# A change to a kernel

A Trainium2 kernel in Tile for eight cores. Each change is traced through the code before it is run; then its result is given, and at the end why.

## The inputs

From the reference program:

~~~python
kernel_name = 'mk_prb_d1_jaxref_r2_cb913a'
_drawn_inputs = setup_float32
def setup_float32(seed: int=0):
    np.random.seed(seed)
    _w = jnp.asarray
    def _L0_attn_setup():
        import jax, jax.numpy as jnp
        import numpy as np
        D_EMB = 512
        D_ATTN = 512
        NUM_HEADS = 16
        HEAD_DIM = D_ATTN // NUM_HEADS
        SEQ = 1024
        BS = 2
        key = jax.random.key(0)
        ks = jax.random.split(key, 6)
        s = 1.0 / np.sqrt(D_EMB)
        return {'x': jax.random.normal(ks[0], (BS, SEQ, D_EMB), dtype=jnp.float32), 'W_q': jax.random.uniform(ks[1], (D_ATTN, D_EMB), jnp.float32, -s, s), 'W_k': jax.random.uniform(ks[2], (D_ATTN, D_EMB), jnp.float32, -s, s), 'W_v': jax.random.uniform(ks[3], (D_ATTN, D_EMB), jnp.float32, -s, s), 'W_o': jax.random.uniform(ks[4], (D_ATTN, D_ATTN), jnp.float32, -s, s), 'b_o': jax.random.uniform(ks[5], (D_ATTN,), jnp.float32, -s, s)}
    _L0_attn_in = _L0_attn_setup()
    def _L0_ffn_setup():
        import jax, jax.numpy as jnp
        import numpy as np
        DIM = 512
        def _reference_tuple_inner(x, W_r, W_k, W_v, mu_r, mu_k):
            B, T, C = x.shape
            x_prev = jnp.concatenate([jnp.zeros((B, 1, C), x.dtype), x[:, :-1, :]], axis=1)
            xr = mu_r * x + (1.0 - mu_r) * x_prev
            xk = mu_k * x + (1.0 - mu_k) * x_prev
            r = jax.nn.sigmoid(jnp.einsum('btc,dc->btd', xr, W_r))
            k = jnp.einsum('btc,dc->btd', xk, W_k)
            k_act = jnp.square(jax.nn.relu(k))
            out = r * jnp.einsum('btc,dc->btd', k_act, W_v)
            new_state = x[:, -1, :]
            return (out, new_state)
        key = jax.random.key(0)
        ks = jax.random.split(key, 6)
        B, T, C = (8, 1024, DIM)
        x = jax.random.normal(ks[0], (B, T, C), dtype=jnp.float32)
        s = 1.0 / np.sqrt(C)
        W_r = jax.random.uniform(ks[1], (C, C), jnp.float32, -s, s)
        W_k = jax.random.uniform(ks[2], (C, C), jnp.float32, -s, s)
        W_v = jax.random.uniform(ks[3], (C, C), jnp.float32, -s, s)
        mu_r = jax.random.uniform(ks[4], (C,), jnp.float32)
        mu_k = jax.random.uniform(ks[5], (C,), jnp.float32)
        return {'x': x, 'W_r': W_r, 'W_k': W_k, 'W_v': W_v, 'mu_r': mu_r, 'mu_k': mu_k}
    _L0_ffn_in = _L0_ffn_setup()
    _d = {'L0_attn_x': _L0_attn_in['x'], 'L0_attn_W_q': _L0_attn_in['W_q'], 'L0_attn_W_k': _L0_attn_in['W_k'], 'L0_attn_W_v': _L0_attn_in['W_v'], 'L0_attn_W_o': _L0_attn_in['W_o'], 'L0_attn_b_o': _L0_attn_in['b_o'], 'L0_ffn_W_r': _L0_ffn_in['W_r'], 'L0_ffn_W_k': _L0_ffn_in['W_k'], 'L0_ffn_W_v': _L0_ffn_in['W_v'], 'L0_ffn_mu_r': _L0_ffn_in['mu_r'], 'L0_ffn_mu_k': _L0_ffn_in['mu_k']}
    _x0 = _d['L0_attn_x']
    _d['L0_attn_x'] = jax.random.normal(jax.random.fold_in(jax.random.key(0), 1), (4, 2048, 512), dtype=_x0.dtype)
    del _x0
    return _d
def setup_float32(seed=0):
    import zlib
    import numpy as np
    out = dict(_drawn_inputs(seed))
    spreads = {}
    factors = {'L0_attn_W_q': 6.755, 'L0_attn_W_k': 6.449, 'L0_ffn_W_r': 3.158, 'L0_ffn_mu_r': 6.455}
    for name, (base, spread) in spreads.items():
        noise = np.random.default_rng([zlib.crc32(name.encode()), seed]).standard_normal(out[name].shape)
        drawn = base * np.exp(spread * noise) if base else spread * noise
        out[name] = jnp.asarray(drawn.astype(out[name].dtype))
    for name, factor in factors.items():
        out[name] = (out[name] * factor).astype(out[name].dtype)
    return out
def setup_inputs():
    return {k: jnp.asarray(v).astype(jnp.bfloat16) for k, v in setup_float32(0).items()}
~~~

## The kernel

This version passes the check below. Parts that the changes do not touch are left out, as marked.

~~~python
import types
import numpy as np
import ml_dtypes
import concourse.bass as bass
from concourse import mybir
from concourse.libnrt import PhysicalAddress, get_dma_mask_from_physical, logical_to_physical_core_id
from concourse.kernels.custom_comms.operand import DstId, remote_transfer
BF = mybir.dt.bfloat16
F32 = mybir.dt.float32
I32 = mybir.dt.int32
OP = mybir.AluOpType
ACTF = mybir.ActivationFunctionType
SCALE = float(1.0 / np.sqrt(32.0))
SHIFT = 45.0
def input_shard_spec():
    return {}
def bits(mask):
    return [e for e in range(16) if mask >> e & 1]
def kernel(tc, ins, outs):
    nc = tc.nc
    x, out = ins["L0_attn_x"], outs[0]
    xf = x[:, :, :].rearrange("b t c -> (b t) c")
# ... lines 23 to 25 left out
    half = pid % 2
    ident_d = nc.inline_tensor(np.eye(128, dtype=ml_dtypes.bfloat16), name="ident_d")
    km = np.zeros((128, 2), np.float32)
    for p in range(128):
        km[p, (p // 32) % 2] = 1.0
    km_d = nc.inline_tensor(km, name="km_d")
    mm = np.zeros((128, 512), np.float32)
    for p in range(128):
        mm[p, 384 + p + 1:] = -1e9
    mm_d = nc.inline_tensor(mm, name="mm_d")
    tm = np.where(np.arange(128)[:, None] > np.arange(128)[None, :], -1e9, 0.0).astype(ml_dtypes.bfloat16)
    hm = np.zeros((128, 2, 2, 128), ml_dtypes.bfloat16)
    for r in range(128):
        for z in range(2):
# ... lines 40 to 44 left out
    with contextlib.ExitStack() as st:
        sb = st.enter_context(tc.sbuf_pool(name="sb", bufs=1))
        wk = st.enter_context(tc.sbuf_pool(name="wk", bufs=2))
        pp = st.enter_context(tc.sbuf_pool(name="pp", bufs=6))
        wn = st.enter_context(tc.sbuf_pool(name="wn", bufs=3))
        ps_s = st.enter_context(tc.psum_pool(name="ps_s", bufs=2))
        ps_a = st.enter_context(tc.psum_pool(name="ps_a", bufs=1))
        ps_m = st.enter_context(tc.psum_pool(name="ps_m", bufs=2))
        def T(shape, dt, name):
            return sb.tile(shape, dt, name=name)
        ET = mybir.EngineType
# ... lines 56 to 60 left out
        QT = T([128, 2, 2048], BF, "QT")
        KV2 = [T([128, 2, 2048], BF, "KA"), T([128, 2, 2048], BF, "KB")]
        V = T([128, 16, 8, 33], BF, "V")
        wcols = lambda n: 512 if n in "orkv" else 256
        WT = {n: T([128, 4, wcols(n)], BF, "wt" + n) for n in "QKVorkv"}
        mur = T([128, 2, 4], BF, "mu")
# ... lines 67 to 73 left out
        LO, HI = slice(0, 64), slice(64, 128)
        ROW = [LO, HI]
        xin = {c: wk.tile([128, 4, 512], BF, name=f"xin{c}", tag="xin") for c in (1, 0, 2, 3)}
        wnat = {}
        def wload(n, name, eng, own=None):
            if own is not None:
                w = wn.tile([128, 2, 512], BF, name="wn" + n, tag="wn")
                src = ins[name][bass.ds(own * 256, 256), :]
            else:
                w = wn.tile([128, 4, 512], BF, name="wn" + n, tag="wn")
                src = ins[name][:, :]
            eng.dma_start(out=w[:], in_=src.rearrange("(n p) c -> p n c", p=128))
            wnat[n] = w
        apid = nc.scalar.partition_id()
        ahalf = apid % 2
        xr4 = lambda c: xf[bass.ds(b0 + c * 512, 512), :].rearrange("(n p) c -> p n c", p=128)
        xoff = [0, 2, 4, 6, 7]
        nc.vector.memset(zer[:], 0.0)
# ... lines 92 to 105 left out
        def load_late():
            for c in (2, 3):
                nc.sync.dma_start(out=xin[c][:], in_=xr4(c))
            for i, name in enumerate(["L0_ffn_mu_r", "L0_ffn_mu_k"]):
                nc.sync.dma_start(out=mur[:, i, :], in_=ins[name][:].rearrange("(n p) -> p n", p=128))
            nc.sync.dma_start(out=bo[:], in_=ins["L0_attn_b_o"][:].unsqueeze(0).to_broadcast([128, 512]))
            for t, (q0, n) in zip(xoff, blocks):
                nc.sync.dma_start(out=xb[:, t:t + n // 256, :], in_=xf[bass.ds(b0 + half * (n // 2) + q0, n // 2), :].rearrange("(n p) c -> p n c", p=128))
        post = []
        def misc(shape, dt=F32):
            return ps_m.tile(shape, dt, name="misc", tag="misc")
        def evac(o, i, eng=None):
            if eng == "act":
                nc.scalar.copy(out=o, in_=i)
            elif eng == "post":
                post.append(lambda: nc.scalar.copy(out=o, in_=i))
            else:
                nc.vector.tensor_copy(o, i)
        def mm(z, o, lhsT, rhs, start, stop):
            nc.tensor.matmul(o, lhsT=lhsT, rhs=rhs, start=start, stop=stop, skip_group_check=True, tile_position=(64 * z, 0))
        def big(o, lhsT, rhs, start, stop):
            nc.tensor.matmul(o, lhsT=lhsT, rhs=rhs, start=start, stop=stop, skip_group_check=True)
        def wt_units(n, eng=None):
            cols = wcols(n)
            step = 1024 // cols
            def u(k0):
                m = misc([128, step, cols], BF)
                for kk in range(step):
                    for a in range(cols // 128):
                        nc.tensor.transpose(m[:, kk, a * 128:(a + 1) * 128], wnat[n][:, a, (k0 + kk) * 128:(k0 + kk + 1) * 128], ident[:])
                evac(WT[n][:, k0:k0 + step, :], m[:], eng)
            return [lambda k0=k0: u(k0) for k0 in range(0, 4, step)]
        def prep_units(c, eng=None):
            mv = wk.tile([128, 4, 2], F32, name="mv", tag="mv")
            rs = wk.tile([128, 4], F32, name="rs", tag="rs")
            xn = wk.tile([128, 4, 512], BF, name="xn", tag="xn")
            def stats(t):
                s6 = wk.tile([128, 6], F32, name="s6", tag="s6")
                nc.vector.bn_stats(s6[:], xin[c][:, t, :])
                nc.vector.bn_aggr(mv[:, t, :], s6[:])
            def rstd():
                v = wk.tile([128, 4], F32, name="v", tag="rv")
                y = wk.tile([128, 4], F32, name="y", tag="ry")
                a = wk.tile([128, 4], F32, name="a", tag="ra")
                nc.vector.tensor_scalar(v[:], mv[:, :, 1], 1e-5, None, OP.add)
                yi, vi = y[:].bitcast(I32), v[:].bitcast(I32)
                nc.vector.tensor_scalar(yi, vi, 1, None, OP.logical_shift_right)
                nc.vector.tensor_scalar(yi, yi, -1, 0x5F3759DF, OP.mult, OP.add)
                for it in range(2):
                    nc.vector.tensor_tensor(a[:], y[:], y[:], OP.mult)
                    nc.vector.scalar_tensor_tensor(a[:], a[:], -0.5, v[:], OP.mult, OP.mult)
                    o = rs if it == 1 else y
                    nc.vector.scalar_tensor_tensor(o[:], a[:], 1.5, y[:], OP.add, OP.mult)
            def norm(t):
                nc.vector.tensor_scalar(xn[:, t, :], xin[c][:, t, :], mv[:, t, 0:1], rs[:, t:t + 1], OP.subtract, OP.mult)
            def tr(t2, engs=(None, None)):
                m = misc([128, 4, 256], BF)
                for k in range(4):
                    for tt in range(2):
                        nc.tensor.transpose(m[:, k, tt * 128:(tt + 1) * 128], xn[:, 2 * t2 + tt, k * 128:(k + 1) * 128], ident[:])
                p0 = 2 + c * 512 + t2 * 256
                for h, e in enumerate(engs):
                    evac(xnT[:, 2 * h:2 * h + 2, p0:p0 + 256], m[:, 2 * h:2 * h + 2], e)
            def proj(n, g, eng=eng):
                m = misc([128, 512])
                p0 = 2 + c * 512
                for k in range(4):
                    big(m[:], WT[n][:, k, g * 128:(g + 1) * 128], xnT[:, k, p0:p0 + 512], k == 0, k == 3)
                sl = slice(c * 512, c * 512 + 512)
                if n == "Q":
                    evac(QT[:, g, sl], m[:], eng)
                else:
                    kt = wk.tile([128, 512], BF, name="kt", tag="kt")
                    evac(kt[:], m[:], "act" if eng == "act" else None)
                    for v in range(2):
                        nc.vector.tensor_scalar(KV2[v][:, g, sl], kt[:], kmask[:, v:v + 1], None, OP.mult)
            def vproj(t2, eng=eng):
                m = misc([128, 2, 8, 32])
                for tt in range(2):
                    p0 = 2 + c * 512 + (2 * t2 + tt) * 128
                    for k in range(4):
                        big(m[:, tt].rearrange("p h d -> p (h d)"), xnT[:, k, p0:p0 + 128], WT["V"][:, k, :], tt == 0 and k == 0, k == 3)
                evac(V[:, 4 * c + 2 * t2:4 * c + 2 * t2 + 2, :, 0:32], m[:], eng)
            return types.SimpleNamespace(stats=stats, rstd=rstd, norm=norm, tr=tr, proj=proj, v=vproj)
        def max_units():
            us = []
            cn = wn.tile([128, 4, 4, 128], BF, name="cn", tag="wn")
            cm = wk.tile([128, 4, 4, 2], F32, name="cm", tag="cm", bufs=1)
            us.append(lambda: nc.gpsimd.memset(cn[:], 0.0))
            for p in range(4):
                g, v = p // 2, p % 2
                for qts in ((0, 2), (1,), (3,)):
                    def u(p=p, g=g, v=v, qts=qts):
                        b = [misc([128, 512]) for _ in range(2)]
                        o = 0
                        for qt in qts:
                            nk = (qt + 1) * 128
                            for z in range(2):
                                mm(z, b[z][:, o:o + nk], QT[ROW[z], g, qt * 128:qt * 128 + 128], KV2[v][ROW[z], g, 0:nk], o == 0, True)
                            o += nk
                        for z in range(2):
                            o = 0
                            for qt in qts:
                                nk = (qt + 1) * 128
                                j = wk.tile([128, 512], BF, name="j", tag="junk", bufs=1)
                                nc.vector.tensor_tensor_reduce(j[:, 0:nk], b[z][:, o:o + nk], cmask[:, 512 - nk:512], 1.0, -3e38, OP.add, OP.max, accum_out=cm[:, p, qt, z:z + 1])
                                o += nk
                    us.append(u)
            def u2(p0):
                for p in (p0, p0 + 1):
                    nc.vector.tensor_scalar(cn[:, p, :, 0:65:64], cm[:, p, :, :], -1.0, None, OP.mult)
                m = misc([128, 2, 4, 128], BF)
                for p in range(2):
                    for qt in range(4):
                        nc.tensor.transpose(m[:, p, qt, :], cn[:, p0 + p, qt, :], ident[:])
                evac(crow[:, p0:p0 + 2, :], m[:].rearrange("q p t r -> q p (t r)"))
            us.append(lambda: u2(0))
            us.append(lambda: u2(2))
            return us
        F_t = {}
        def ffn_units(bi):
# ... lines 227 to 229 left out
            xo = wk.tile([128, 4, 260], BF, name="xo", tag="xo")
            d = wk.tile([128, 4, 256], BF, name="d", tag="d", bufs=1)
            xx = [wk.tile([128, 4, 256], BF, name=f"xx{i}", tag=f"xx{i}") for i in range(2)]
            ka = wk.tile([128, 4, 256], BF, name="ka", tag="ka")
            th = wk.tile([128, 2, 512], F32, name="th", tag="th", bufs=1)
            Ft = wk.tile([128, 2, 512], BF, name="Ft", tag="Ft", bufs=4)
            F_t[bi] = Ft
            def load():
                nc.sync.dma_start(out=xo[:, :, 0:no + 1], in_=xnT[:, :, bass.ds(half * no + (q0 + 1), no + 1)])
            def diff(k):
                nc.gpsimd.tensor_tensor(d[:, k, 0:no], xo[:, k, 0:no], xo[:, k, 1:no + 1], OP.subtract)
            def mix(i, k):
                nc.vector.tensor_scalar(xx[i][:, k, 0:no], d[:, k, 0:no], omu[:, i, k:k + 1], None, OP.mult)
                nc.gpsimd.tensor_tensor(xx[i][:, k, 0:no], xx[i][:, k, 0:no], xo[:, k, 1:no + 1], OP.add)
            def bias(t, h):
                sl = slice(256 * h, 256 * h + 256)
                nc.gpsimd.tensor_tensor(xb[:, xoff[bi] + t, sl], xb[:, xoff[bi] + t, sl], bo[:, sl], OP.add)
            def rproj(t):
                m = misc([128, 512])
                for k in range(4):
                    big(m[:], xx[0][:, k, t * 128:(t + 1) * 128], WT["r"][:, k, :], k == 0, k == 3)
                post.append(lambda: nc.scalar.activation(th[:, t, :], m[:], ACTF.Tanh, scale=0.5))
            def kproj(h):
# ... lines 253 to 258 left out
                kr = wk.tile([128, 4, 256], BF, name="kr", tag="kr")
# ... lines 260 to 269 left out
        def consts():
            nc.vector.tensor_scalar(omu[:], mur[:], -1.0, 1.0, OP.mult, OP.add)
        CT = [wk.tile([128, 2, 2, n // 2], BF, name=f"ct{i}", tag="ct") for i, (q0, n) in enumerate(blocks)]
        CX = [T([128, 2, 2, n // 2], BF, f"cx{i}") for i, (q0, n) in enumerate(blocks)]
        OO = [wk.tile([128, n // 256, 512], BF, name=f"oo{i}", tag="oo") for i, (q0, n) in enumerate(blocks)]
        OG = [nc.dram_tensor(f"og{i}", [128, 8, n // 256, 512], BF) if i < 3 else T([128, 8, n // 256, 512], BF, f"og{i}") for i, (q0, n) in enumerate(blocks)]
        with tc.collective(replica_groups=[list(range(8))], shared_outs=[t[:] for t in CX] + [t[:, :, :, :] for t in OG], sems=10) as cc:
            sx, sg = cc.sems[:5], cc.sems[5:]
            def exch(bi):
# ... lines 279 to 288 left out
                cc.wait_inc(sx[bi], 16, acquire=[CX[bi][:]], expected_ns=1500)
            def gather(bi):
                q0, n = blocks[bi]
                for arm in tc.SwitchCoreId([mybir.EngineType.Pool, mybir.EngineType.SP], n=512):
                    ps = arm.pa.phys
                    me = arm.logical % 8
                    pd = logical_to_physical_core_id(arm.logical - me, arm.node_id_4, trn_type="TRN2")
                    sel = bits(get_dma_mask_from_physical(ps, pd))[:8]
                    cc.remote_dma(OG[bi][:, me, :, :], OO[bi][:], remote_sem=sg[bi], pid=PhysicalAddress.from_phys(pd).pnc, routing_id=arm.pa.rid, dma_engine_mask=sum(1 << e for e in sel))
                    if me == 0:
                        cc.wait_inc(sg[bi], 64, acquire=[OG[bi][:, :, :, :]])
                        ov = of.rearrange("(b r) c -> b r c", b=4)[:, q0:q0 + n, :].rearrange("b (h t p) c -> p b h t c", h=2, p=128)
                        for b in range(4):
                            nc.sync.dma_start(out=ov[:, b], in_=OG[bi][:, 2 * b:2 * b + 2, :, :])
            ctxs = {}
            def ctr(bi):
                q0, n = blocks[bi]
                nq, no = n // 128, n // 2
                ctx = ctxs[bi]
                m = misc([128, 2, 2, no], BF)
                for e in range(nq):
                    for g in range(2):
                        hf, off = divmod(e * 128, no)
                        nc.tensor.transpose(m[:, hf, g, off:off + 128], ctx[:, e, g * 128:(g + 1) * 128], ident[:])
                evac(CT[bi][:], m[:])
                exch(bi)
            def oproj(bi, t):
                m = misc([128, 512])
                for k in range(4):
                    big(m[:], CX[bi][:, k // 2, k % 2, t * 128:(t + 1) * 128], WT["o"][:, k, :], k == 0, k == 3)
                nc.vector.tensor_tensor(OO[bi][:, t, :], m[:], F_t[bi][:, t, :], OP.add)
            ck = dict(pe=0.0, act=0.0, dve=0.0, pool=0.0)
            banks = [0.0, 0.0]
            end = {}
            units = []
            LAT = 130.0
            def add(name, fn, deps=(), pe=1052.0, mode=128, chain=(), nb=1, pre=0.0):
                units.append(types.SimpleNamespace(name=name, fn=fn, deps=list(deps), pe=pe, mode=mode, chain=list(chain), nb=nb, pre=pre))
            def ready(u):
                return max([0.0] + [end[d] + l for d, l in u.deps]) if all(d in end for d, l in u.deps) else 1e18
            def issue(u):
                t0 = ck["pe"]
                u.fn()
                units.remove(u)
                t = ready(u)
                if u.pre:
                    t = ck["dve"] = max(ck["dve"], t) + u.pre
                    t += LAT
                if u.pe:
                    for _ in range(u.nb):
                        t = max(t, banks.pop(0))
                    t = max(ck["pe"], t) + u.pe + (217.0 if u.mode == 128 else 0.0)
                    ck["pe"] = t
                free = None
                for e, d in u.chain:
                    t = ck[e] = max(ck[e], t + LAT) + d
                    free = free or t + LAT
                if u.pe:
                    banks.extend([free] * u.nb)
                end[u.name] = t + LAT
                return ck["pe"] - t0
            def pick(only=None):
                for u in [u for u in units if not u.pe]:
                    e = u.chain[0][0] if u.chain else None
                    if only is not None and u.name not in only:
                        continue
                    if e is None:
                        if ready(u) <= ck["pe"]:
                            issue(u)
                    elif ck[e] <= ck["pe"] + 300.0 and ready(u) <= max(ck["pe"], ck[e]):
                        issue(u)
                for u in units:
                    if only is not None and u.name not in only:
                        continue
                    if u.pe and ready(u) <= ck["pe"] + 100.0 and max(banks[:u.nb]) <= ck["pe"] + 300.0 and (not u.pre or ck["dve"] <= ck["pe"]):
                        return u
                return None
            def force(names):
                any(n not in end for n in names) and print('DBGF', round(ck['pe']/1000,1), [n for n in names if n not in end])
                only = set(names)
                for u in reversed(units):
                    if u.name in only:
                        only.update(d for d, l in u.deps)
                while any(n not in end for n in names):
                    u = pick(only)
                    if u:
                        issue(u)
                    else:
                        ck["pe"] += 100.0
                    flush()
            def flush():
                while post:
                    post.pop(0)()
            def make_steps(bi):
                q0, n = blocks[bi]
                nkt = (q0 + n) // 128
                order = list(range(q0 // 128, nkt)) + list(range(q0 // 128))
                w = 512 // n
                order = [tuple(order[a:a + w]) for a in range(0, len(order), w)]
                return [(bi, p, i, i == order[0], i == order[-1]) for p in range(4) for i in order]
            S, acc, Pt, tS, tP = {}, {}, {}, {}, {}
            sfree, accf = [0.0, 0.0], [0.0]
            def geo(st):
                q0, n = blocks[st[0]]
                tiles = []
                for j, kt in enumerate(st[2]):
                    lo = max(0, kt * 128 - q0)
                    tiles.append((kt, lo, j * n - (lo if j else 0), kt * 128 >= q0))
                return q0, n, tiles, tiles[0][1], tiles[-1][2] + n
            def cost(cols):
                return max(25.0, cols / 1.95)
            def sstep(st):
                bi, p, ks, first, last = st
                q0, n, tiles, lo0, hi0 = geo(st)
                exact = q0 == 0
                g, v = p // 2, p % 2
                m = ps_s.tile([128, 2, 512], F32, name="S", tag="S")
                S[st] = m
                t = max(ck["pe"], sfree.pop(0))
                for a, (i, lo, cb, dia) in enumerate(tiles):
                    for z in range(2):
                        mm(z, m[:, z, cb + lo:cb + n], KV2[v][ROW[z], g, i * 128:(i + 1) * 128], QT[ROW[z], g, q0 + lo:q0 + n], a == 0, not exact)
                    t += cost(n - lo)
                    if exact:
                        if dia:
                            for k in range(2):
                                w = 64 + 64 * k
                                for z in range(2):
                                    mm(z, m[:, z, lo:lo + w], hmask[ROW[z], 0, k, :], hmask[ROW[z], 1, k, 0:w], False, False)
                                t += cost(w)
                        for z in range(2):
                            mm(z, m[:, z, lo:n], ones[ROW[z], :], crow[ROW[z], p, q0 + lo:q0 + n], False, True)
                        t += cost(n - lo)
                ck["pe"] = t
                tS[st] = t + LAT
            def expstep(st):
                bi, p, ks, first, last = st
                q0, n, tiles, lo0, hi0 = geo(st)
                exact = q0 == 0
                P = pp.tile([128, 2, 512], BF, name="P", tag="P")
                Pt[st] = P
                nc.scalar.activation(P[:, :, lo0:hi0], S.pop(st)[:, :, lo0:hi0], ACTF.Exp, bias=(0.0 if exact else -SHIFT), scale=SCALE)
                if not exact:
                    for i, lo, cb, dia in tiles:
                        if dia:
                            d = P[:, :, cb + lo:cb + lo + 128]
                            nc.gpsimd.affine_select(d, d, [[0, 2], [1, 128]], OP.is_ge, 0.0, base=0, channel_multiplier=-1)
                ex = 2 * (hi0 - lo0) / 1.2 + 51.0
                ck["act"] = max(ck["act"], tS.pop(st)) + ex
                sfree.append(ck["act"] + LAT)
                tP[st] = ck["act"] + LAT
                if not exact:
                    for _ in [d for d in tiles if d[3]]:
                        ck["pool"] = max(ck["pool"], tP[st]) + 350.0
                        tP[st] = ck["pool"] + LAT
                return ex
            def pvstep(st):
                bi, p, ks, first, last = st
                q0, n, tiles, lo0, hi0 = geo(st)
                nq = n // 128
                g, v = p // 2, p % 2
                P = Pt.pop(st)
                if bi not in ctxs:
                    ctxs[bi] = wk.tile([128, 4, 256], BF, name="ctx", tag="ctx")
                ctx = ctxs[bi]
                if first:
                    acc[p] = [ps_a.tile([128, 4, 2, 33], F32, name=f"acc{z}", tag=f"acc{z}") for z in range(2)]
                t = max(ck["pe"], tP.pop(st), accf[0] if first else 0.0)
                for a, (i, lo, cb, dia) in enumerate(tiles):
                    for e in range(lo // 128, nq):
                        t += 50.0
                        for hh in range(2):
                            for z in range(2):
                                mm(z, acc[p][z][:, e, hh, :], P[ROW[z], hh, cb + e * 128:cb + (e + 1) * 128], V[ROW[z], i, 4 * g + v + 2 * hh, :], first and a == 0 and e == lo // 128 and hh == 0, last)
                if last:
                    t1 = wk.tile([128, 4, 2, 33], F32, name="t1", tag="t1")
                    t2 = wk.tile([128, 4, 2, 33], F32, name="t2", tag="t2")
                    rl = wk.tile([128, 4, 2], F32, name="rl", tag="rl")
                    nc.vector.tensor_copy(t1[:, 0:nq], acc[p][1][:, 0:nq])
                    nc.vector.tensor_tensor(t2[:, 0:nq], acc[p][0][:, 0:nq], t1[:, 0:nq], OP.add)
                    nc.vector.tensor_copy(lall[:, bi, p, 0:nq, :], t2[:, 0:nq, :, 32])
                    nc.vector.reciprocal(rl[:, 0:nq], lall[:, bi, p, 0:nq, :])
                    for hh in range(2):
                        h = 4 * g + v + 2 * hh
                        nc.vector.tensor_tensor(ctx[:, 0:nq, h * 32:h * 32 + 32], t2[:, 0:nq, hh, 0:32], rl[:, 0:nq, hh:hh + 1].to_broadcast([128, nq, 32]), OP.mult)
                    d = max(ck["dve"], t + LAT)
                    accf[0] = d + 250.0 * nq / 2 + LAT * 2
                    ck["dve"] = d + 700.0 + 190.0 * nq
                    if p == 3:
                        end[f"ctx{bi}"] = ck["dve"] + LAT
                ck["pe"] = t
            def spin(n):
                b = misc([128, 512])
                for _ in range(n):
                    big(b[:, 0:256], zer[:, 0:128], zer[:, 0:256], True, True)
            with tc.manual_schedule(engines={ET.PE, ET.Activation, ET.DVE}):
                spin(18)
                p1 = prep_units(1, "act")
                p0 = prep_units(0, 'post')
                for t in range(4):
                    p1.stats(t)
                for n in "QK":
                    for u in wt_units(n, "act"):
                        u()
                p1.rstd()
                spin(12)
                for t2 in range(2):
                    p1.norm(2 * t2)
                    p1.norm(2 * t2 + 1)
                    p1.tr(t2, (None, "act"))
                p0.stats(0)
                p1.proj("Q", 0)
# ... lines 501 to 503 left out
                p0.stats(3)
                for u in wt_units("V", "act"):
                    u()
                p0.rstd()
                for t in range(4):
                    p0.norm(t)
            with tc.manual_schedule(engines={ET.PE, ET.Activation, ET.DVE, ET.Pool}):
                load_late()
                p1.v(0)
                p1.v(1)
                end["n01"] = 0.0
                end["n03"] = 500.0
                end["tr11"] = 0.0
                def add_ln(c, pu, dep=()):
                    for t in range(4):
                        add(f"s{c}{t}", lambda t=t: pu.stats(t), dep, pe=0.0, chain=[("dve", 750.0)])
                    add(f"rs{c}", pu.rstd, [(f"s{c}3", 0)], pe=0.0, chain=[("dve", 1700.0)])
                    for t in range(4):
                        add(f"n{c}{t}", lambda t=t: pu.norm(t), [(f"rs{c}", 0)], pe=0.0, chain=[("dve", 323.0)])
                def add_tr(c, pu):
                    for t2 in range(2):
                        add(f"tr{c}{t2}", lambda t2=t2: pu.tr(t2), [(f"n{c}{2 * t2 + 1}", 0)], pe=856.0, chain=[("dve", 670.0)])
                def add_p(c, pu, what):
                    for w in what.split():
                        fn = (lambda w=w: pu.v(int(w[1]))) if w[0] == "V" else (lambda w=w: pu.proj(w[0], int(w[1])))
                        add(f"{w}{c}", fn, [(f"tr{c}1", 0)], chain=[("dve", 598.0), ("dve", 526.0)] if w[0] == "K" else [("act", 478.0)])
                def add_w(n, name, dep):
                    add(f"L{n}", lambda: wload(n, name, nc.sync), dep, pe=0.0)
                    for k, u in enumerate(wt_units(n)):
                        add(f"w{n}{k}", u, [(f"L{n}", 4000)], pe=856.0, chain=[("dve", 598.0)])
                prevf = [None]
                def add_fl(bi, dep=[]):
                    f = ffn_units(bi)
                    q0 = blocks[bi][0]
                    c = q0 // 512
                    old = [(f"fr{prevf[0]}0", 0), (f"fk{prevf[0]}0", 0)] if prevf[0] is not None else []
                    prevf[0] = bi
                    add(f"fl{bi}", f.load, [(f"tr{c}1", 2000)] + ([(f"tr{c - 1}1", 2000)] if c and q0 % 512 == 0 else []) + old + dep, pe=0.0)
                    for k in range(4):
                        add(f"fd{bi}{k}", lambda k=k: f.diff(k), [(f"fl{bi}", 3000)], pe=0.0, chain=[("pool", 623.0)])
                    for i in range(2):
                        for k in range(4):
                            add(f"f{'mn'[i]}{bi}{k}", lambda i=i, k=k: f.mix(i, k), [(f"fd{bi}{k}", 0), ("consts", 0)], pe=0.0, chain=[("dve", 196.0), ("pool", 623.0)])
                    for t in range(f.nt):
                        for h in range(2):
                            add(f"fb{bi}{t}{h}", lambda t=t, h=h: f.bias(t, h), [(f"fn{bi}3", 0)], pe=0.0, chain=[("pool", 623.0)])
                    return f
                def add_f(bi, f):
                    for t in range(f.nt):
                        add(f"fr{bi}{t}", lambda t=t: f.r(t), [(f"fm{bi}3", 0), ("wr1", 0)], chain=[("act", 478.0)])
                    for h in range(f.nk):
                        add(f"fk{bi}{h}", lambda h=h: f.k(h), [(f"fn{bi}3", 0), ("wk1", 0)], chain=[("dve", 602.0), ("dve", 335.0)])
                    for t in range(f.nt):
                        add(f"fv{bi}{t}", lambda t=t: f.v(t), [(f"fk{bi}{f.nk - 1}", 0), (f"fr{bi}{t}", 0), (f"fb{bi}{t}1", 0), ("wv1", 0)], chain=[("dve", 602.0), ("pool", 1246.0)])
                def add_ctr(bi):
                    add(f"ctr{bi}", lambda: ctr(bi), [(f"ctx{bi}", 0)], pe=856.0 * blocks[bi][1] / 512, chain=[("dve", 598.0)])
                def add_o(bi):
                    nt = blocks[bi][1] // 256
                    for t in range(nt):
                        add(f"o{bi}{t}", lambda t=t: oproj(bi, t), [(f"ctr{bi}", 5500), (f"fv{bi}{t}", 0), ("wo1", 0)], chain=[("dve", 602.0)])
                    add(f"g{bi}", lambda: gather(bi), [(f"o{bi}{nt - 1}", 0)], pe=0.0)
                mx = max_units()
                def add_mx(k, dep):
                    add(f"mx{k}", mx[k], [(dep, 0)], pe=[263.0, 131.0, 263.0][(k - 1) % 3], mode=64, chain=[("dve", [1340.0, 670.0, 1204.0][(k - 1) % 3])], nb=2)
                add_tr(0, p0)
                add_p(0, p0, "K0 V0 V1")
                p2 = prep_units(2, "post")
                add_ln(2, p2)
                add("mx0", mx[0], pe=0.0, chain=[("pool", 1000.0)])
                add("Q1b", lambda: p1.proj("Q", 1, "post"), chain=[("act", 478.0)])
                add("K1b", lambda: p1.proj("K", 1, "post"), chain=[("dve", 598.0), ("dve", 526.0)])
                add_p(0, p0, "K1")
                add_tr(2, p2)
                add_p(2, p2, "K0 Q0 V0 V1 K1 Q1")
                add("consts", consts, [("V12", 0)], pe=0.0, chain=[("dve", 80.0)])
                add_w("r", "L0_ffn_W_r", [("V10", 4000)])
                add_w("k", "L0_ffn_W_k", [("V10", 6000)])
                f0 = add_fl(0, [("V12", 0)])
                add_ctr(0)
                add_p(0, p0, "Q0")
                add_w("v", "L0_ffn_W_v", [("wr1", 0)])
                for k in range(1, 7):
                    add_mx(k, "Q00")
                    if k == 2:
                        add_p(0, p0, "Q1")
                p3 = prep_units(3)
                add_ln(3, p3, [("Q10", 0)])
                add("mx13", mx[13], [("mx6", 0)], pe=856.0, chain=[("dve", 598.0)], pre=250.0)
                add_w("o", "L0_attn_W_o", [("wk1", 0)])
                add_f(0, f0)
                for k in range(7, 13):
                    add_mx(k, "Q10")
                add_o(0)
                add("mx14", mx[14], [("mx12", 0)], pe=856.0, chain=[("dve", 598.0)], pre=250.0)
                add_tr(3, p3)
                f1 = add_fl(1)
                add_ctr(1)
# ... lines 601 to 613 left out
                add_f(4, f4)
                need = {1: ["Q02", "K02", "V12"], 2: ["mx13", "ctr0"], 3: ["K03", "Q03", "V13", "ctr1"], 4: ["ctr2"]}
                allst = [s for b in range(5) for s in make_steps(b)]
                EVERY = [900.0, 900.0, 1500.0, 1400.0, 1400.0]
                def before(st):
                    bi, p, i, first, last = st
                    if bi == 0 and i[0] < 4:
                        force(["K00"])
                    elif p == 2 and first:
                        force({0: ["Q1b", "K1b", "K10"], 1: ["K12", "Q12"], 2: ["mx14"], 3: ["K13", "Q13"], 4: []}[bi])
                    elif p == 0 and first and bi:
                        force(need[bi])
                pend = []
                hold = [0]
                def pv_one():
                    st = pend.pop(0)
                    if st[0] == 0 and st[2][0] < 4:
                        force(["V10"])
                    pvstep(st)
                sstep(allst[0])
                since = 0.0
                for k, st in enumerate(allst):
                    if k + 1 < len(allst):
                        before(allst[k + 1])
                    since += expstep(st)
                    if st[3]: print('DBG', st, {k:round(v/1000,1) for k,v in ck.items()}, [u.name for u in units][:8])
                    flush()
                    pend.append(st)
                    for _ in range(2):
                        if pend and (len(pend) >= 5 or max(tP[pend[0]], accf[0] if pend[0][3] else 0.0) <= ck["pe"] + 50.0):
                            pv_one()
                    if k + 1 < len(allst):
                        sstep(allst[k + 1])
                    if len(pend) >= 3 and max(tP[pend[0]], accf[0] if pend[0][3] else 0.0) <= ck["pe"] + 50.0:
                        pv_one()
                    while True:
                        u = pick()
                        if not u or (since < EVERY[st[0]] and ck["act"] - ck["pe"] < 0.6 * u.pe):
                            break
                        if since >= EVERY[st[0]]:
                            since = 0.0
                        issue(u)
                while pend:
                    pv_one()
                force([u.name for u in units])
                ctr(4)
                oproj(4, 0)
                gather(4)
~~~

## The check

Each version is built for the chip and then run in the instruction-level simulator with its race detector on. The run must end, and the outputs must be finite and agree with the reference within bounds. A version can fail by a data race, a semaphore race, a deadlock, NaN or inf, wrong values, a read of memory that it has not written, or a refusal by the build. The simulator fills memory that was never written with NaN and refuses most reads of bytes that still belong to an earlier tile. Tile gives a tile its slot at its first write; tiles of one tag take their slots in the order in which the code first writes them, while other ready work may be reordered; a deadlock over slots is found when the kernel is built. The race detector takes semaphore waits and drains, with what follows from them, as order. Queue order serves between TensorE's matmuls and transposes, except in the row-tile case below; on another engine it does not order a compute instruction's write after an earlier compute instruction's read, whatever the distance. It also counts as data races, when nothing orders them, two engines on one PSUM bank and 32-partition quadrant, reads included; two matmuls from different row tiles of one tiling mode into one bank and quadrant; and two Pool instructions in which different Q7 cores both read or both write the same 16 partitions, the cores being counted from each operand's start partition. A wait on an engine's compute instruction covers its earlier compute instructions. Most reads of SBUF or PSUM bytes last written under another tensor's name are refused, padding included.

## Change 1, to the kernel above

~~~diff
--- before.py
+++ after.py
@@ -47,9 +47,8 @@
         wk = st.enter_context(tc.sbuf_pool(name="wk", bufs=2))
         pp = st.enter_context(tc.sbuf_pool(name="pp", bufs=6))
         wn = st.enter_context(tc.sbuf_pool(name="wn", bufs=3))
-        ps_s = st.enter_context(tc.psum_pool(name="ps_s", bufs=2))
+        ps_s = st.enter_context(tc.psum_pool(name="ps_s", bufs=3))
         ps_a = st.enter_context(tc.psum_pool(name="ps_a", bufs=1))
-        ps_m = st.enter_context(tc.psum_pool(name="ps_m", bufs=2))
         def T(shape, dt, name):
             return sb.tile(shape, dt, name=name)
         ET = mybir.EngineType
@@ -112,8 +111,27 @@
             for t, (q0, n) in zip(xoff, blocks):
                 nc.sync.dma_start(out=xb[:, t:t + n // 256, :], in_=xf[bass.ds(b0 + half * (n // 2) + q0, n // 2), :].rearrange("(n p) c -> p n c", p=128))
         post = []
+        pair, paired = [None, 0], [False]
+        ring, ptr, cur, wait = [0.0] * 3, [0], [0], [0.0]
+        def slot(name):
+            cur[0] = ptr[0] % 3
+            wait[0] = ring[cur[0]]
+            ptr[0] += 1
+            return ps_s.tile([128, 2, 512], F32, name=name, tag="S")
         def misc(shape, dt=F32):
-            return ps_m.tile(shape, dt, name="misc", tag="misc")
+            if pair[0] is None or pair[1] == 2:
+                pair[:] = [slot("misc"), 0]
+            v = pair[0][:, pair[1], :]
+            pair[1] += 1
+            if not paired[0]:
+                pair[0] = None
+            if dt == BF:
+                v = v.bitcast(BF)
+            v = v[:, 0:int(np.prod(shape[1:]))]
+            names = "abc"[:len(shape) - 1]
+            if len(names) == 1:
+                return v
+            return v.rearrange(f"p ({' '.join(names)}) -> p {' '.join(names)}", **dict(zip(names, shape[1:])))
         def evac(o, i, eng=None):
             if eng == "act":
                 nc.scalar.copy(out=o, in_=i)
@@ -318,7 +336,6 @@
                     big(m[:], CX[bi][:, k // 2, k % 2, t * 128:(t + 1) * 128], WT["o"][:, k, :], k == 0, k == 3)
                 nc.vector.tensor_tensor(OO[bi][:, t, :], m[:], F_t[bi][:, t, :], OP.add)
             ck = dict(pe=0.0, act=0.0, dve=0.0, pool=0.0)
-            banks = [0.0, 0.0]
             end = {}
             units = []
             LAT = 130.0
@@ -328,6 +345,10 @@
                 return max([0.0] + [end[d] + l for d, l in u.deps]) if all(d in end for d, l in u.deps) else 1e18
             def issue(u):
                 t0 = ck["pe"]
+                if u.nb == 2:
+                    pair[0] = None
+                first = pair[0] is None or pair[1] == 2
+                wait[0] = 0.0
                 u.fn()
                 units.remove(u)
                 t = ready(u)
@@ -335,16 +356,14 @@
                     t = ck["dve"] = max(ck["dve"], t) + u.pre
                     t += LAT
                 if u.pe:
-                    for _ in range(u.nb):
-                        t = max(t, banks.pop(0))
-                    t = max(ck["pe"], t) + u.pe + (217.0 if u.mode == 128 else 0.0)
+                    t = max(ck["pe"], t, wait[0]) + u.pe + (217.0 if u.mode == 128 and first else 0.0)
                     ck["pe"] = t
                 free = None
                 for e, d in u.chain:
                     t = ck[e] = max(ck[e], t + LAT) + d
                     free = free or t + LAT
                 if u.pe:
-                    banks.extend([free] * u.nb)
+                    ring[cur[0]] = max(0.0 if first else ring[cur[0]], free)
                 end[u.name] = t + LAT
                 return ck["pe"] - t0
             def pick(only=None):
@@ -360,7 +379,7 @@
                 for u in units:
                     if only is not None and u.name not in only:
                         continue
-                    if u.pe and ready(u) <= ck["pe"] + 100.0 and max(banks[:u.nb]) <= ck["pe"] + 300.0 and (not u.pre or ck["dve"] <= ck["pe"]):
+                    if u.pe and ready(u) <= ck["pe"] + 100.0 and (ring[ptr[0] % 3] <= ck["pe"] + 300.0 or not u.pe) and (not u.pre or ck["dve"] <= ck["pe"]):
                         return u
                 return None
             def force(names):
@@ -387,7 +406,7 @@
                 order = [tuple(order[a:a + w]) for a in range(0, len(order), w)]
                 return [(bi, p, i, i == order[0], i == order[-1]) for p in range(4) for i in order]
             S, acc, Pt, tS, tP = {}, {}, {}, {}, {}
-            sfree, accf = [0.0, 0.0], [0.0]
+            sslot, accf = {}, [0.0]
             def geo(st):
                 q0, n = blocks[st[0]]
                 tiles = []
@@ -402,9 +421,11 @@
                 q0, n, tiles, lo0, hi0 = geo(st)
                 exact = q0 == 0
                 g, v = p // 2, p % 2
-                m = ps_s.tile([128, 2, 512], F32, name="S", tag="S")
+                pair[0] = None
+                m = slot("S")
+                sslot[st] = cur[0]
                 S[st] = m
-                t = max(ck["pe"], sfree.pop(0))
+                t = max(ck["pe"], wait[0])
                 for a, (i, lo, cb, dia) in enumerate(tiles):
                     for z in range(2):
                         mm(z, m[:, z, cb + lo:cb + n], KV2[v][ROW[z], g, i * 128:(i + 1) * 128], QT[ROW[z], g, q0 + lo:q0 + n], a == 0, not exact)
@@ -435,7 +456,7 @@
                             nc.gpsimd.affine_select(d, d, [[0, 2], [1, 128]], OP.is_ge, 0.0, base=0, channel_multiplier=-1)
                 ex = 2 * (hi0 - lo0) / 1.2 + 51.0
                 ck["act"] = max(ck["act"], tS.pop(st)) + ex
-                sfree.append(ck["act"] + LAT)
+                ring[sslot.pop(st)] = ck["act"] + LAT
                 tP[st] = ck["act"] + LAT
                 if not exact:
                     for _ in [d for d in tiles if d[3]]:
@@ -511,22 +532,22 @@
                 load_late()
                 p1.v(0)
                 p1.v(1)
-                end["n01"] = 0.0
+                end.update({"n00": 0.0, "n02": 0.0, "n01": 0.0, "tr10": 0.0})
                 end["n03"] = 500.0
                 end["tr11"] = 0.0
                 def add_ln(c, pu, dep=()):
                     for t in range(4):
                         add(f"s{c}{t}", lambda t=t: pu.stats(t), dep, pe=0.0, chain=[("dve", 750.0)])
-                    add(f"rs{c}", pu.rstd, [(f"s{c}3", 0)], pe=0.0, chain=[("dve", 1700.0)])
+                    add(f"rs{c}", pu.rstd, [(f"s{c}{t}", 0) for t in range(4)], pe=0.0, chain=[("dve", 1700.0)])
                     for t in range(4):
                         add(f"n{c}{t}", lambda t=t: pu.norm(t), [(f"rs{c}", 0)], pe=0.0, chain=[("dve", 323.0)])
                 def add_tr(c, pu):
                     for t2 in range(2):
-                        add(f"tr{c}{t2}", lambda t2=t2: pu.tr(t2), [(f"n{c}{2 * t2 + 1}", 0)], pe=856.0, chain=[("dve", 670.0)])
+                        add(f"tr{c}{t2}", lambda t2=t2: pu.tr(t2), [(f"n{c}{2 * t2}", 0), (f"n{c}{2 * t2 + 1}", 0)], pe=856.0, chain=[("dve", 670.0)])
                 def add_p(c, pu, what):
                     for w in what.split():
                         fn = (lambda w=w: pu.v(int(w[1]))) if w[0] == "V" else (lambda w=w: pu.proj(w[0], int(w[1])))
-                        add(f"{w}{c}", fn, [(f"tr{c}1", 0)], chain=[("dve", 598.0), ("dve", 526.0)] if w[0] == "K" else [("act", 478.0)])
+                        add(f"{w}{c}", fn, [(f"tr{c}0", 0), (f"tr{c}1", 0)], chain=[("dve", 598.0), ("dve", 526.0)] if w[0] == "K" else [("act", 478.0)])
                 def add_w(n, name, dep):
                     add(f"L{n}", lambda: wload(n, name, nc.sync), dep, pe=0.0)
                     for k, u in enumerate(wt_units(n)):
@@ -546,25 +567,25 @@
                             add(f"f{'mn'[i]}{bi}{k}", lambda i=i, k=k: f.mix(i, k), [(f"fd{bi}{k}", 0), ("consts", 0)], pe=0.0, chain=[("dve", 196.0), ("pool", 623.0)])
                     for t in range(f.nt):
                         for h in range(2):
-                            add(f"fb{bi}{t}{h}", lambda t=t, h=h: f.bias(t, h), [(f"fn{bi}3", 0)], pe=0.0, chain=[("pool", 623.0)])
+                            add(f"fb{bi}{t}{h}", lambda t=t, h=h: f.bias(t, h), [(f"fn{bi}{k}", 0) for k in range(4)], pe=0.0, chain=[("pool", 623.0)])
                     return f
                 def add_f(bi, f):
                     for t in range(f.nt):
-                        add(f"fr{bi}{t}", lambda t=t: f.r(t), [(f"fm{bi}3", 0), ("wr1", 0)], chain=[("act", 478.0)])
+                        add(f"fr{bi}{t}", lambda t=t: f.r(t), [(f"fm{bi}{k}", 0) for k in range(4)] + [("wr0", 0), ("wr1", 0)], chain=[("act", 478.0)])
                     for h in range(f.nk):
-                        add(f"fk{bi}{h}", lambda h=h: f.k(h), [(f"fn{bi}3", 0), ("wk1", 0)], chain=[("dve", 602.0), ("dve", 335.0)])
+                        add(f"fk{bi}{h}", lambda h=h: f.k(h), [(f"fn{bi}{k}", 0) for k in range(4)] + [("wk0", 0), ("wk1", 0)], chain=[("dve", 602.0), ("dve", 335.0)])
                     for t in range(f.nt):
-                        add(f"fv{bi}{t}", lambda t=t: f.v(t), [(f"fk{bi}{f.nk - 1}", 0), (f"fr{bi}{t}", 0), (f"fb{bi}{t}1", 0), ("wv1", 0)], chain=[("dve", 602.0), ("pool", 1246.0)])
+                        add(f"fv{bi}{t}", lambda t=t: f.v(t), [(f"fk{bi}{h}", 0) for h in range(f.nk)] + [(f"fr{bi}{t}", 0), (f"fb{bi}{t}0", 0), (f"fb{bi}{t}1", 0), ("wv0", 0), ("wv1", 0)], chain=[("dve", 602.0), ("pool", 1246.0)])
                 def add_ctr(bi):
                     add(f"ctr{bi}", lambda: ctr(bi), [(f"ctx{bi}", 0)], pe=856.0 * blocks[bi][1] / 512, chain=[("dve", 598.0)])
                 def add_o(bi):
                     nt = blocks[bi][1] // 256
                     for t in range(nt):
-                        add(f"o{bi}{t}", lambda t=t: oproj(bi, t), [(f"ctr{bi}", 5500), (f"fv{bi}{t}", 0), ("wo1", 0)], chain=[("dve", 602.0)])
-                    add(f"g{bi}", lambda: gather(bi), [(f"o{bi}{nt - 1}", 0)], pe=0.0)
+                        add(f"o{bi}{t}", lambda t=t: oproj(bi, t), [(f"ctr{bi}", 5500), (f"fv{bi}{t}", 0), ("wo0", 0), ("wo1", 0)], chain=[("dve", 602.0)])
+                    add(f"g{bi}", lambda: gather(bi), [(f"o{bi}{t}", 0) for t in range(nt)], pe=0.0)
                 mx = max_units()
                 def add_mx(k, dep):
-                    add(f"mx{k}", mx[k], [(dep, 0)], pe=[263.0, 131.0, 263.0][(k - 1) % 3], mode=64, chain=[("dve", [1340.0, 670.0, 1204.0][(k - 1) % 3])], nb=2)
+                    add(f"mx{k}", mx[k], [(d, 0) for d in dep], pe=[263.0, 131.0, 263.0][(k - 1) % 3], mode=64, chain=[("dve", [1340.0, 670.0, 1204.0][(k - 1) % 3])], nb=2)
                 add_tr(0, p0)
                 add_p(0, p0, "K0 V0 V1")
                 p2 = prep_units(2, "post")
@@ -581,20 +602,20 @@
                 f0 = add_fl(0, [("V12", 0)])
                 add_ctr(0)
                 add_p(0, p0, "Q0")
-                add_w("v", "L0_ffn_W_v", [("wr1", 0)])
+                add_w("v", "L0_ffn_W_v", [("wr0", 0), ("wr1", 0)])
                 for k in range(1, 7):
-                    add_mx(k, "Q00")
+                    add_mx(k, ("Q00", "K00"))
                     if k == 2:
                         add_p(0, p0, "Q1")
                 p3 = prep_units(3)
                 add_ln(3, p3, [("Q10", 0)])
-                add("mx13", mx[13], [("mx6", 0)], pe=856.0, chain=[("dve", 598.0)], pre=250.0)
-                add_w("o", "L0_attn_W_o", [("wk1", 0)])
+                add("mx13", mx[13], [(f"mx{k}", 0) for k in range(7)], pe=856.0, chain=[("dve", 598.0)], pre=250.0)
+                add_w("o", "L0_attn_W_o", [("wk0", 0), ("wk1", 0)])
                 add_f(0, f0)
                 for k in range(7, 13):
-                    add_mx(k, "Q10")
+                    add_mx(k, ("Q10", "K10"))
                 add_o(0)
-                add("mx14", mx[14], [("mx12", 0)], pe=856.0, chain=[("dve", 598.0)], pre=250.0)
+                add("mx14", mx[14], [(f"mx{k}", 0) for k in range(7, 13)], pe=856.0, chain=[("dve", 598.0)], pre=250.0)
                 add_tr(3, p3)
                 f1 = add_fl(1)
                 add_ctr(1)
@@ -614,7 +635,7 @@
                 add_f(4, f4)
                 need = {1: ["Q02", "K02", "V12"], 2: ["mx13", "ctr0"], 3: ["K03", "Q03", "V13", "ctr1"], 4: ["ctr2"]}
                 allst = [s for b in range(5) for s in make_steps(b)]
-                EVERY = [900.0, 900.0, 1500.0, 1400.0, 1400.0]
+                EVERY = [1100.0, 1700.0, 1900.0, 1900.0, 1900.0]
                 def before(st):
                     bi, p, i, first, last = st
                     if bi == 0 and i[0] < 4:
@@ -630,29 +651,40 @@
                     if st[0] == 0 and st[2][0] < 4:
                         force(["V10"])
                     pvstep(st)
-                sstep(allst[0])
+                paired[0] = True
+                for st in allst[:2]:
+                    before(st)
+                    sstep(st)
                 since = 0.0
+                def pv_ready():
+                    return pend and max(tP[pend[0]], accf[0] if pend[0][3] else 0.0) <= ck["pe"] + 50.0
                 for k, st in enumerate(allst):
-                    if k + 1 < len(allst):
-                        before(allst[k + 1])
                     since += expstep(st)
                     if st[3]: print('DBG', st, {k:round(v/1000,1) for k,v in ck.items()}, [u.name for u in units][:8])
                     flush()
                     pend.append(st)
                     for _ in range(2):
-                        if pend and (len(pend) >= 5 or max(tP[pend[0]], accf[0] if pend[0][3] else 0.0) <= ck["pe"] + 50.0):
+                        if len(pend) >= 5 or pv_ready():
                             pv_one()
-                    if k + 1 < len(allst):
-                        sstep(allst[k + 1])
-                    if len(pend) >= 3 and max(tP[pend[0]], accf[0] if pend[0][3] else 0.0) <= ck["pe"] + 50.0:
-                        pv_one()
                     while True:
                         u = pick()
-                        if not u or (since < EVERY[st[0]] and ck["act"] - ck["pe"] < 0.6 * u.pe):
+                        if not u or (since < 2 * EVERY[st[0]] and ring[ptr[0] % 3] - ck["pe"] < 0.8 * u.pe):
                             break
-                        if since >= EVERY[st[0]]:
-                            since = 0.0
                         issue(u)
+                        since -= EVERY[st[0]] * u.pe / 1052.0
+                        u = pick()
+                        if pair[0] is not None and pair[1] == 1 and u and u.nb == 1:
+                            issue(u)
+                            since -= EVERY[st[0]] * u.pe / 1052.0
+                        pair[0] = None
+                        flush()
+                        if pv_ready():
+                            pv_one()
+                    if k + 2 < len(allst):
+                        before(allst[k + 2])
+                        sstep(allst[k + 2])
+                    if len(pend) >= 3 and pv_ready():
+                        pv_one()
                 while pend:
                     pv_one()
                 force([u.name for u in units])
~~~

### Trace

1. Hunks in order.
- Pools: `ps_s` goes from 2 to 3 buffers and `ps_m` is deleted.
- `misc` becomes a half of an "S" tile, through `pair`, `slot` and `ring`, with bitcast and rearrange for bf16 and shaped views.
- `banks` is removed, and `issue` and `pick` consult `ring`.
- `sfree` becomes `sslot`/`ring`, and `sstep` closes any open pair and takes a slot.
- `end` gets n00, n02 and tr10. Dependency lists widen (rs, tr, projections, fb, fr, fk, fv, o, g, mx, wv, wo).
- `EVERY` grows. The main loop issues S two steps ahead instead of one and issues units in pairs.

2. PSUM space. An S tile is 2*512*4 = 4096 bytes, two banks, so three take six. Each `acc{z}` is 4*2*33*4 = 1056 bytes, one bank, two in all. The sum is eight banks, exactly the Trainium skill's count per partition. It fits.

3. Does every `misc` shape fit one half? bf16: [2,512], [4,256], [2,4,128] and ctr's [2,2,256] are 1024 elements, 2048 bytes. fp32: [512] and [2,8,32] are 512 elements. `v[:, 0:int(np.prod(shape[1:]))]` cuts smaller ones, such as ctr with no=128. `pair[0][:, pair[1], :]` selects one bank, so no matmul crosses a bank. The ffn `kproj` and `vproj` lines are left out; a one-bank `ps_m` tile held them before.

4. Can two halves disturb each other? By the Trainium skill `first_mm` clears bits over the one bank of its output, so a start in half 1 leaves half 0 alone. A DVE or ACT evacuation of half 0 and a PE write to half 1 are in different banks. Units reusing a half begin with a start flag or a transpose; the second V region has no start but finds its bits cleared by the first.

5. Row tiles. In `mx`, `issue` runs `if u.nb == 2: pair[0] = None`, so b[0] and b[1] are halves 0 and 1 of one fresh tile. Row tile z=0 writes one bank and z=1 the other, as in `sstep`. The `nb == 1` test keeps mx out of a half-used pair.

6. Slots on the first trips. Block offsets are partly left out; the bi==0 rule and `exact` suggest block 0 starts at 512 with keys 4,5,6,7,0,1,2,3. S0, S1 take slots 2, 0; exp0 follows; S2 takes 1; exp1; S3 takes 2 after exp0. At k=2, exp2 is emitted, then `before` forces K00: tr00 and tr01 share one pair, K00 takes another, then S4 comes. S3 is still unread by exp3 then. If S4 had to wait for S3's slot, would that be a cycle? exp3 needs only S3, earlier ACT work and a P slot; none needs S4. PE waits, ACT proceeds.

7. P slots. `len(pend) >= 5` forces a PV, so at most four steps remain pending when the next P is written, with six buffers. Those PVs precede the later S on PE. This holds two ahead as well.

8. Posted evacuations. The first unit of a pair may append to `post`, and the second is issued before `flush()`. Could the second read what is still only posted? A PE unit depending on the first has ready at least pe+130+478+130, while `pick` admits only pe+100. So fv cannot follow its own fr there. Non-PE units have their own tests in `pick`; those hanging on posted units are consts, the fl loads, the weight loads and stats, which read mu, xnT, DRAM and xin, not what is posted. `flush()` comes before `pv_one` and `sstep`, and after each unit in `force`.

9. `force(["V10"])` does not name V00, though keys 0 and 1 need it. Can V00 be skipped? Run the clocks. pe is 460 after S0 and S1. Exps add 904, 691, 478, 264 to `since`. k=0 breaks: since 904 < 2200 and ring[1] is 0. At k=1 and k=2 the next ring entry is too late. The forced tr00, tr01, K00 bring pe to about 6246. At k=3 `since` is 2337, over 2200, and `pick` returns V00, the earliest ready unit; V10 follows into its other half. Both precede the PV of key 0.

10. The same for V12 without V02. Block 0 sums to about 4*5953 = 23.8 us, near 20 units at 1100 each, and nine units lie between V10 and V12 inclusive, V02 ahead of V12 with the same dependencies. V02 is out well before step 30. For V13 and V03, blocks 1 and 2 add about 38.3/1.7 + 9.3/1.9, some 27 units, against roughly 25 queued, part of those being earlier work. Lines 601 to 613 are left out, so V03's place is not seen; it precedes V13 inside `add_p`, with equal readiness.

11. Are S inputs ready two ahead? `before(allst[k + 2])` stands right before `sstep(allst[k + 2])`. Block 2 forces mx13, now depending on mx0 to mx6, and mx14 on mx7 to mx12, so the parts of `cm` and `cn` that each `u2` reads are written before it. Q00 and K00 come through mx. This closes a gap rather than opening one.

12. Can `force` spin for ever? ctr0, ctr1, ctr2 need end["ctx…"] from p==3 of a block that ended many steps earlier: 16 steps of block 2 separate block 1 from ctr1's force, while pend holds four at most. Dependencies precede their users in `units`, so the reversed walk collects them, and pe advances by 100 until ring permits.

13. Other tags. wn: cn takes its slot at mx0, then r and k; v waits for wr0 and wr1, o for wk0 and wk1. th has one buffer: fr1 needs fl1 after fr00 and fk00, then 3000 ns and Pool diffs and mixes, so fv0, listed earlier, should go first. The widened fr/fk lists also ensure all f0 mixes are emitted before the next diff.

14. Weighing. No step ends in a fault. The riskiest new access is the half-tile `misc` view inside the shared S ring; `v = pair[0][:, pair[1], :]`, one bank each, closes it, along with `flush()` before `sstep`. What stays open is the forced V lists in late blocks and the hidden unit order. The forecast is that it passes.

Verdict before the run: it passes the check (chance of passing: 76 in 100).

### Result

The version passed the check.

## Why change 1 passed

A near version read memory that it had not written, or went out of bounds:

~~~text
concourse.bass_interp.WorkerFailure: Worker process crashed during simulation: 1 (exit code 1), 2 (exit code 1), 3 (exit code 1), 4 (exit code 1), 5 (exit code 1), 6 (exit code 1), 7 (exit code 1), 8 (exit code 1)
Worker 1 raised RuntimeError: Attempt to read data for sbuf tensor xnT_118 (id: 10) accessed memory that's partially uninitialized
(The other workers' errors are in this exception's `raised`, and on stderr.)
~~~

From that version to this one (the hunks that bear on the fault; 3 others are left out):

~~~diff
--- before.py
+++ after.py
@@ -533,5 +533,5 @@
                 p1.v(0)
                 p1.v(1)
-                end["n01"] = 0.0
+                end.update({"n00": 0.0, "n02": 0.0, "n01": 0.0, "tr10": 0.0})
                 end["n03"] = 500.0
                 end["tr11"] = 0.0
@@ -539,14 +539,14 @@
                     for t in range(4):
                         add(f"s{c}{t}", lambda t=t: pu.stats(t), dep, pe=0.0, chain=[("dve", 750.0)])
-                    add(f"rs{c}", pu.rstd, [(f"s{c}3", 0)], pe=0.0, chain=[("dve", 1700.0)])
+                    add(f"rs{c}", pu.rstd, [(f"s{c}{t}", 0) for t in range(4)], pe=0.0, chain=[("dve", 1700.0)])
                     for t in range(4):
                         add(f"n{c}{t}", lambda t=t: pu.norm(t), [(f"rs{c}", 0)], pe=0.0, chain=[("dve", 323.0)])
                 def add_tr(c, pu):
                     for t2 in range(2):
-                        add(f"tr{c}{t2}", lambda t2=t2: pu.tr(t2), [(f"n{c}{2 * t2 + 1}", 0)], pe=856.0, chain=[("dve", 670.0)])
+                        add(f"tr{c}{t2}", lambda t2=t2: pu.tr(t2), [(f"n{c}{2 * t2}", 0), (f"n{c}{2 * t2 + 1}", 0)], pe=856.0, chain=[("dve", 670.0)])
                 def add_p(c, pu, what):
                     for w in what.split():
                         fn = (lambda w=w: pu.v(int(w[1]))) if w[0] == "V" else (lambda w=w: pu.proj(w[0], int(w[1])))
-                        add(f"{w}{c}", fn, [(f"tr{c}1", 0)], chain=[("dve", 598.0), ("dve", 526.0)] if w[0] == "K" else [("act", 478.0)])
+                        add(f"{w}{c}", fn, [(f"tr{c}0", 0), (f"tr{c}1", 0)], chain=[("dve", 598.0), ("dve", 526.0)] if w[0] == "K" else [("act", 478.0)])
                 def add_w(n, name, dep):
                     add(f"L{n}", lambda: wload(n, name, nc.sync), dep, pe=0.0)
~~~

The place most likely to break is the first forced projection. `force` issues only units in `only`, grown through `u.deps`, so a projection pulls in exactly what its dependency list names. Each `tr` writes 256 columns of `xnT`; `proj` reads 512.

In the near version `K00` listed only `tr01`, so `force(["K00"])` left out `tr00`. The larger issue threshold and the shared ring mean no unit needing PE is issued at k=0, 1 or 2: `since` is 904 against 2200 at k=0, and the next ring entry is later than pe+300 at the other two. The force at k=2 then ran `tr01` and `K00`, and `K00` read half a chunk of `xnT` unwritten. That fits "xnT_118 … partially uninitialized"; the message does not name the reader, so `K00` is likely.

The line that keeps it right is `add(f"{w}{c}", fn, [(f"tr{c}0", 0), (f"tr{c}1", 0)], ...)`. The seeded `n00` and `n02` let the longer `tr` lists become ready; no printed list names `tr10`.

The kernel before the change had the short list too. There `since` 904 passed 900 at k=0, and `tr00` went out before the force at k=3.

The deciding rule is in the code (`force` follows only listed dependencies); the message supplies the refusal of unwritten bytes.

On a chip. No chip run of this version is shown, and a pass in the simulator leaves that open.

The trace in hindsight. The forecast was right. Step 6 carries it: "forces K00: tr00 and tr01 share one pair". This is true, but only because the new projection list names `tr00`, a line the trace never quoted or tested. Step 9's clocks (460, 2337, 6246) recount correctly and show that no unit needing PE is issued before that force.

Step 10 is false in "nine units lie between V10 and V12 inclusive". Counting units that use PE: V10, Q1b, K1b, K10, tr20, tr21, K02, Q02, V02, V12, which is ten.

Steps 3, 6, 10 and 13 lean partly on left-out lines (`blocks`, `kproj`, `vproj`, lines 601 to 613). The pass settles the doubts over forced V lists and hidden unit order for this schedule in the simulator.

To carry over. When a change delays background units in a scheduler whose `force` follows only listed dependencies, check that each forced unit lists every writer of the bytes it reads, not just the last one in list order.
